# A change to a kernel

A Trainium2 kernel in raw Bass for eight cores. Each change is traced through the code before it is run; then its result is given, and at the end why.

## The inputs

From the reference program:

~~~python
kernel_name = 'mk_conv_seq_d2_conv_nchw64_778ff8'
_drawn_inputs = setup_inputs
def setup_inputs(seed: int = 0):
    np.random.seed(seed)
    _w = jnp.asarray
    def _rec_inputs():
        import jax
        import jax.numpy as jnp
        _gk = jax.random.key(seed)
        x = -0.0009438 + 1 * jax.random.normal(jax.random.fold_in(_gk, 1), (2, 64, 96, 96), jnp.float32)
        return x
    x = _rec_inputs()
    def _L0_conv_setup():
        import jax, jax.numpy as jnp
        import numpy as np
        B, C, IC, H, W = (2, 64, 32, 96, 96)
        key = jax.random.key(seed)
        ks = jax.random.split(key, 8)
        s_in = 1.0 / np.sqrt(C)
        s_ic = 1.0 / np.sqrt(IC)
        return {'x': jax.random.normal(ks[0], (B, C, H, W), dtype=jnp.float32), 'Wg': jax.random.uniform(ks[1], (IC, C), jnp.float32, -s_in, s_in), 'bg': jax.random.uniform(ks[2], (IC,), jnp.float32, -s_in, s_in), 'Wt': jax.random.uniform(ks[3], (IC, C), jnp.float32, -s_in, s_in), 'bt': jax.random.uniform(ks[4], (IC,), jnp.float32, -s_in, s_in), 'Wp': jax.random.uniform(ks[5], (IC, C), jnp.float32, -s_in, s_in), 'bp': jax.random.uniform(ks[6], (IC,), jnp.float32, -s_in, s_in), 'Wo': jax.random.uniform(ks[7], (C, IC), jnp.float32, -s_ic, s_ic), 'bo': jax.random.uniform(jax.random.fold_in(key, 9), (C,), jnp.float32, -s_ic, s_ic)}
    _L0_conv_all = _L0_conv_setup()
    _L0_conv_in = {k: v for k, v in _L0_conv_all.items() if k in ('Wg', 'bg', 'Wt', 'bt', 'Wp', 'bp', 'Wo', 'bo', )}
    del _L0_conv_all
    def _L1_conv_setup():
        import jax, jax.numpy as jnp
        import numpy as np
        key = jax.random.key(seed)
        ks = jax.random.split(key, 7)
        B, C, H, W = (4, 64, 64, 64)
        C8 = C // 8
        return {'x': jax.random.normal(ks[0], (B, C, H, W), dtype=jnp.float32), 'Wq': jax.random.normal(ks[1], (C8, C), dtype=jnp.float32) * 0.05, 'bq': jax.random.normal(ks[2], (C8,), dtype=jnp.float32) * 0.05, 'Wk': jax.random.normal(ks[3], (C8, C), dtype=jnp.float32) * 0.05, 'bk': jax.random.normal(ks[4], (C8,), dtype=jnp.float32) * 0.05, 'Wv': jax.random.normal(ks[5], (C, C), dtype=jnp.float32) * 0.05, 'bv': jax.random.normal(ks[6], (C,), dtype=jnp.float32) * 0.05}
    _L1_conv_all = _L1_conv_setup()
    _L1_conv_in = {k: v for k, v in _L1_conv_all.items() if k in ('Wq', 'bq', 'Wk', 'bk', 'Wv', 'bv', )}
    del _L1_conv_all
    return {
        "x": x,
        "L0_conv_Wg": _L0_conv_in["Wg"],
        "L0_conv_bg": _L0_conv_in["bg"],
        "L0_conv_Wt": _L0_conv_in["Wt"],
        "L0_conv_bt": _L0_conv_in["bt"],
        "L0_conv_Wp": _L0_conv_in["Wp"],
        "L0_conv_bp": _L0_conv_in["bp"],
        "L0_conv_Wo": _L0_conv_in["Wo"],
        "L0_conv_bo": _L0_conv_in["bo"],
        "L1_conv_Wq": _L1_conv_in["Wq"],
        "L1_conv_bq": _L1_conv_in["bq"],
        "L1_conv_Wk": _L1_conv_in["Wk"],
        "L1_conv_bk": _L1_conv_in["bk"],
        "L1_conv_Wv": _L1_conv_in["Wv"],
        "L1_conv_bv": _L1_conv_in["bv"],
    }
def setup_inputs(seed=0):
    import zlib
    import numpy as np
    out = dict(_drawn_inputs(seed))
    spreads = {}
    factors = {'L0_conv_bt': 4.802, 'L0_conv_bp': 8.0, 'L1_conv_bq': 8.0, 'L1_conv_bk': 8.0}
    for name, (base, spread) in spreads.items():
        noise = np.random.default_rng([zlib.crc32(name.encode()), seed]).standard_normal(out[name].shape)
        drawn = base * np.exp(spread * noise) if base else spread * noise
        out[name] = jnp.asarray(drawn.astype(out[name].dtype))
    for name, factor in factors.items():
        out[name] = (out[name] * factor).astype(out[name].dtype)
    return out
~~~

## The kernel

This version passes the check below. Parts that the changes do not touch are left out, as marked.

~~~python
from contextlib import ExitStack
import concourse.bass as bass
from concourse import mybir
F32 = mybir.dt.float32
F32R = mybir.dt.float32r
ALU = mybir.AluOpType
ACT = mybir.ActivationFunctionType
AX = mybir.AxisListType
CORES = 8
C = 64
D = 32
DQ = 8
BANK = 512
K = 128
P3 = 3 * D
W_T, W_P, W_QK = 0, 2 * P3, 4 * P3
W_G = W_QK + 4 * D
W_V = W_G + 2 * D
W_O = W_V + 2 * C
W_BG = W_O + 4 * C
W_BV = W_BG + D
W_BT = W_BV + C
W_BP, W_BQK, W_BO = W_BT + 1, W_BT + 2, W_BT + 3
W_LOW, W_BLOW = W_BT + 4, W_BT + 5
W_COLS = W_BT + 6
def attention_kernel(nc, x, wpack, out):
    H = x.shape[1]
    N = 2 * H
    OWN = out.shape[1]
    T = N // 128
    TH = T // 2
    CH = H // BANK
    assert H % BANK == 0 and N % 128 == 0
    PARTS = CH
    PW = H // PARTS
    AU = -(-H // (2 * BANK))
    AW = [H // (4 * AU) * 2 + 2 * (u < H % (4 * AU) // 4) for u in range(AU)]
    A_AT = [2 * sum(AW[:u]) for u in range(AU)]
    A_UNITS = T * AU
    A_LEAD = 3
    assert 2 * sum(AW) == H and max(AW) <= BANK
    UW = 3 * BANK
    THIRDS = N // (2 * UW)
    QW = UW // 4
    QZ = BANK - QW
    ZE = 4
    P_SLOTS = 4
    TT = T // THIRDS
    B_UNITS = THIRDS * T * 2
    assert THIRDS * 2 * UW == N
    X1 = H // QW
    X_SETS = X1 // 4
    X_SET = H // X_SETS
    VT = 4
    V_JOBS = TH // VT
    CHANGE = [("qk", 0), ("qk", 1), ("qk", 2), ("v", 0), *[("x1", k) for k in range(4, 8)], ("qk", 3), ("v", 1),
              ("x1", 8), ("x1", 9), ("qk", 4), ("x1", 10), ("qk", 5), ("x1", 11), ("qk", 6), ("qk", 7), ("v", 2),
              ("qk", 8), ("qk", 9), ("scores", 0), ("qk", 10), ("qk", 11)]
    QK_BANKS = 3
    V_EARLY = sum(name == "v" for name, _ in CHANGE)
    V_AFTER = {j: V_EARLY + j - 1 for j in range(1, 1 + V_JOBS - V_EARLY)}
    assert X1 == 12 and V_JOBS % V_EARLY == 0
    BLOCKS = N // BANK
    OWN_BLOCKS = OWN // BANK
    EXTRA = OWN - OWN_BLOCKS * BANK
# ... lines 66 to 69 left out
    CHUNKS = [first_a[:2], first_b[:2], [first_a[2], first_b[2]]] + [others[k:k + 2] for k in range(0, len(others), 2)]
    NJ = len(CHUNKS)
    OWN_CHUNKS = 3
    JW = 2 * BANK
    P_RING, X_RING = 3, 2
    GROUP = 4
    KEPT = 2 * GROUP
    PIECES = [(k, c) for k in range(OWN_BLOCKS) for c in range(2)]
    FILL_AT = ((1, 5), (1, 8), (2, 1), (2, 3))
    PW1 = BANK // 2
    FLUSH_AT = 7
    BUFFERS = 3
    SLOTS = []
    for t in range(T + 1):
        for j in range(NJ if t < T else 0):
            SLOTS.append(("scores", t, j))
            if j == FLUSH_AT and t and t % GROUP == 0:
                SLOTS.append(("flush", t // GROUP - 1, 0))
    SLOTS.append(("flush", T // GROUP - 1, 0))
    assert T % GROUP == 0
    ctx = ExitStack()
    with ctx:
        def sb(name, shape, dt=F32, stack=ctx):
            return stack.enter_context(nc.sbuf_tensor(name, shape, dt))
        def sem(name):
            return ctx.enter_context(nc.semaphore(name))
# ... lines 96 to 118 left out
                z_sb = sb("z_sb", [128, 2, QW], F32, pass_b)
                yn = sb("yn", [128, 2 * THIRDS, QW], F32, pass_b)
        with ExitStack() as l1:
            qk_hi = sb("qk_hi", [128, QK_BANKS, QW], F32R, l1)
            qk = sb("qk", [128, H], F32R, l1)
            vT = sb("vT", [128, T * C], F32, l1)
            p1 = sb("p1", [128, P_RING, 2, JW], F32, l1)
            p1_third = sb("p1_third", [128, X_RING, JW], F32, l1)
            p1_extra = sb("p1_extra", [128, KEPT, 2, EXTRA], F32, l1)
            vw = sb("vw", [128, KEPT, OWN_CHUNKS, C], F32, l1)
            stat = sb("stat", [128, 2, 4 * NJ + 3], F32, l1)
        ps = ctx.enter_context(nc.psum_tensor("ps", [128, 8, BANK], F32))
        warm_zero = sem("warm_zero")
        w_in, x_in = sem("w_in"), [sem(f"x_in{k}") for k in range(PARTS)]
# ... lines 133 to 142 left out
        q_zero, qk_mm, qk_hi_done, qk_done, k_in = (sem(n) for n in ("q_zero", "qk_mm", "qk_hi_done", "qk_done", "k_in"))
        q_in = [sem(f"q_in{k}") for k in range(X_SETS)]
        v_mm, v_out, v_done, last_vw_done = (sem(n) for n in ("v_mm", "v_out", "v_done", "last_vw_done"))
        t_mm, t_max, t_exp = sem("t_mm"), sem("t_max"), sem("t_exp")
        m_min, m_exp, m_sum, m_inv, vw_done = (sem(n) for n in ("m_min", "m_exp", "m_sum", "m_inv", "vw_done"))
        extra_kept, fill_mm, flush_mm, flush_added, own_added = (sem(n) for n in ("extra_kept", "fill_mm", "flush_mm", "flush_added", "own_added"))
        result_out = sem("result_out")
        jobs = [(name, c) for c in range(CH) for name in ("sum", "diff")]
        jobs[4:4] = [("theta", 0), ("theta", 1)]
        def job_bank(k):
            return (k - len(jobs)) % 8
        GT = 3
        BLOCK_UNITS = BANK // 128 * AU
        AT_UNIT = {}
# ... lines 157 to 165 left out
        A_ORDER = [("diff", 0)]
# ... lines 167 to 173 left out
        RING = [item for item in A_ORDER if item[0] != "sum"]
        LATE = [item for item in RING if item[0] in ("theta", "phi")]
        stacks = {"theta": (th, W_T, 1, W_BT), "phi": (ph, W_P, 2, W_BP)}
        def ring_banks(d):
            return ps[:, 4 * (d % 2) + 2:4 * (d % 2) + 4, :]
        def stack_weights(name, k):
            half = k // CH
            return w[:, stacks[name][1] + half * P3:stacks[name][1] + (half + 1) * P3]
        def block_of_x(k):
            return x_sb[:, k % CH * BANK:(k % CH + 1) * BANK]
        def split_target(name, c):
            if name in ("sum", "diff"):
                at = int(name == "diff") * H + c * BANK
                return psd[0:P3, at:at + BANK], 2, W_BP if name == "sum" else None
            dst, _, lo, bias = stacks[name]
            return dst[0:P3, c * BANK:(c + 1) * BANK], lo, bias
        def by_array(g):
            return g % (2 * T) // 2 % ZE == ZE - 1
        def unit(g):
            return ps[:, 3 * (g % 2):3 * (g % 2) + 3, :]
        def v_bank(k):
            return ps[:, 7 if k <= V_EARLY else 6 + (k - V_EARLY - 1) % 2, :]
        def buffer(r):
            return ps[:, 2 * (r % BUFFERS):2 * (r % BUFFERS) + 2, :]
        def count(r, kind):
            return sum(s[0] == kind for s in SLOTS[:r + 1])
        NM, SS, EE, ES, MIN, SUM, INV = 0, NJ, 2 * NJ, 3 * NJ, 4 * NJ, 4 * NJ + 1, 4 * NJ + 2
        block = ctx.enter_context(nc.Block())
        @block.sync
        def _(sp):
            sp.dma_start(w[:, :], wpack).then_inc(w_in, 16)
            for k in range(PARTS):
                sp.dma_start(x_sb[:, k * PW:(k + 1) * PW], x[:, k * PW:(k + 1) * PW]).then_inc(x_in[k], 16)
            for third in range(THIRDS):
                if third < THIRDS - 1:
                    sp.wait_ge(d_read, RING.index(("maxima", third)) + 1)
                else:
                    sp.wait_ge(nm_copied, 1)
                for k in range(2):
                    sp.dma_start(th[P3 + k:P3 + k + 1, third * TT * 128:(third + 1) * TT * 128].bitcast(F32)
                                 .rearrange("a (t n) -> a t n", n=128),
                                 nmT[:, third, k, :].bitcast(F32)).then_inc(nm_in[third], 16)
            def move(dst, group, at, end):
                h = group % 2
                return sp.dma_start(dst[0:D, h * H + at:h * H + end].bitcast(F32),
                                    qk[D * group:D * group + D, at:end].bitcast(F32))
            sp.wait_ge(q_zero, 1)
            for k in range(X_SETS):
                sp.wait_ge(qk_done, 4 * (k + 1))
                move(psd, 0, k * X_SET, (k + 1) * X_SET).then_inc(q_in[k], 16)
                move(psd, 1, k * X_SET, (k + 1) * X_SET).then_inc(q_in[k], 16)
                if k == 0:
                    move(th, 2, 0, X_SET).then_inc(q_in[k], 16)
            move(th, 2, X_SET, H).then_inc(k_in, 16)
            move(th, 3, 0, H).then_inc(k_in, 16)
            parts = [(k * BANK, (k + 1) * BANK, own_added, k + 1) for k in range(OWN_BLOCKS)]
            parts += [(OWN_BLOCKS * BANK, OWN, flush_added, T // GROUP)]
            for at, end, done, n in parts:
                sp.wait_ge(done, n)
                sp.dma_start(out[:, at:end], x_sb[:, at:end]).then_inc(result_out, 16)
            sp.wait_ge(result_out, 16 * len(parts))
        @block.tensor
        def _(pe):
# ... lines 237 to 241 left out
            for k, (name, c) in enumerate(jobs):
# ... lines 243 to 246 left out
                lhs = w_half[:, int(name == "diff"), :] if name in ("sum", "diff") else stack_weights(name, c)
                nc.tensor.matmul(ps[0:P3, job_bank(k), :], lhs, block_of_x(c), start=True, stop=True).then_inc(proj_mm, 1)
            pe.wait_ge(rest_zero, 2)
            def half_unit(k, g, banks):
                t, u = divmod(g, AU)
                for c in range(2):
                    col = A_AT[u] + c * AW[u]
                    mm = nc.tensor.matmul(banks[:, c, 0:AW[u]], th[:, t * 128:(t + 1) * 128],
                                          psd[:, k * H + col:k * H + col + AW[u]], start=True, stop=True)
                return mm
# ... lines 257 to 292 left out
            def scores0(g):
                third, i = divmod(g, 2 * T)
                t, h = divmod(i, 2)
                if i == 0:
                    pe.wait_ge(nm_in[third], 32)
                for c in range(3):
                    at = (third * 2 + h) * UW + c * BANK
                    mm = nc.tensor.matmul(unit(g)[:, c, :], ph[:, t * 128:(t + 1) * 128], th[:, at:at + BANK],
                                          start=True, stop=True)
                mm.then_inc(st_mm, 1)
# ... lines 303 to 329 left out
            def project_out(k):
                if k >= 4:
                    pe.wait_ge(x1_done, k - 3)
                pe.wait_ge(y_done, 2 * THIRDS - 2 + k // 4)
                for h in range(2):
                    mm = nc.tensor.matmul(ps[C * h:C * h + C, k % 4, 0:QW],
                                          w[:, W_O + C * (k % 4):W_O + C * (k % 4 + 1)],
                                          yn[:, THIRDS * h + k // 4, :], start=True, stop=True)
                mm.then_inc(wo_mm, 1)
# ... lines 339 to 360 left out
            def project_qk(k):
                if k >= QK_BANKS:
                    pe.wait_ge(qk_done, k - QK_BANKS + 1)
                pe.wait_ge(x1_done, k + 1)
                nc.tensor.matmul(ps[:, 4 + k % QK_BANKS, 0:QW], w[:, W_QK:W_QK + 4 * D],
                                 x_sb[:, k * QW:(k + 1) * QW], start=True, stop=True).then_inc(qk_mm, 1)
            def project_v(k):
                if k == V_EARLY + 1:
                    pe.wait_ge(qk_done, X1)
                elif k:
                    pe.wait_ge(v_out, k if k <= V_EARLY else k - 1)
                pe.wait_ge(x1_done, -(-(k + 1) * VT * 128 // QW))
                for t in range(VT):
                    mm = nc.tensor.matmul(v_bank(k)[:, t * 2 * C:(t + 1) * 2 * C],
                                          x_sb[:, (k * VT + t) * 128:(k * VT + t + 1) * 128],
                                          w[:, W_V:W_V + 2 * C], start=True, stop=True)
                mm.then_inc(v_mm, 1)
# ... lines 378 to 380 left out
            def scores1(r):
                _, t, j = SLOTS[r]
                if t == 0 and j in (0, 3, 6):
                    pe.wait_ge(q_in[j // 3], 16 * (3 if j == 0 else 2))
                for c in range(2):
                    at = CHUNKS[j][c] * BANK
                    mm = nc.tensor.matmul(buffer(r)[:, c, :], th[:, t * 128:(t + 1) * 128], psd[:, at:at + BANK],
                                          start=True, stop=True)
                mm.then_inc(t_mm, 1)
            for name, k in CHANGE:
                if name == "x1":
# ... lines 392 to 400 left out
            def fill(t, piece):
                k, c = PIECES[piece]
                if piece == 0:
                    pe.wait_ge(*((vw_done, t + 1) if t < T - 1 else (last_vw_done, 1)))
                for h in range(2):
                    mm = nc.tensor.matmul(ps[C * h:C * h + C, 6 + k, c * PW1:(c + 1) * PW1], vw[:, t % KEPT, h, :],
                                          p1[:, t % P_RING, h, k * BANK + c * PW1:k * BANK + (c + 1) * PW1],
                                          start=(t == 0 and c == 0), stop=(t == T - 1), skip_group_check=True)
                mm.then_inc(fill_mm, 1)
            for r, (kind, t, j) in enumerate(SLOTS):
                if r >= BUFFERS:
                    if SLOTS[r - BUFFERS][0] == "scores":
                        pe.wait_ge(t_exp, count(r - BUFFERS, "scores"))
                    else:
                        pe.wait_ge(flush_added, count(r - BUFFERS, "flush"))
                if kind == "flush":
                    if t == T // GROUP - 1:
                        for piece, (later, _) in enumerate(FILL_AT):
                            if later == 2:
                                fill(T - 2, piece)
                    pe.wait_ge(extra_kept, (t + 1) * GROUP)
                    for n in range(GROUP):
                        if t * GROUP + n == T - 1:
                            for piece in range(len(PIECES)):
                                fill(T - 1, piece)
                        at = (t * GROUP + n) % KEPT
                        for h in range(2):
                            mm = nc.tensor.matmul(buffer(r)[C * h:C * h + C, 0, 0:EXTRA], vw[:, at, 2, :],
                                                  p1_extra[:, at, h, :], start=(n == 0), stop=(n == GROUP - 1))
                    mm.then_inc(flush_mm, 1)
                    continue
                if t == 0 and j == 2:
# ... lines 433 to 435 left out
                if t == 1 and j == 0:
                    pe.wait_ge(k_in, 32)
                    pe.wait_ge(v_out, V_JOBS)
                if r:
                    scores1(r)
                for piece, (later, after) in enumerate(FILL_AT):
                    if t >= later and j == after:
                        fill(t - later, piece)
        @block.scalar
        def _(act):
            act.wait_ge(warm_zero, 1)
            nc.scalar.activation(warm_exp[:, :], warm[:, 0:1], ACT.Exp)
            act.wait_ge(w_in, 16)
            for k, (name, c) in enumerate(jobs):
                dst, _, bias = split_target(name, c)
                act.wait_ge(proj_mm, k + 1)
                if bias is None:
                    ins = nc.scalar.activation(dst, ps[0:P3, job_bank(k), :], ACT.Copy)
                else:
                    ins = nc.scalar.activation(dst, ps[0:P3, job_bank(k), :], ACT.Identity, bias=w[0:P3, bias:bias + 1])
                ins.then_inc(proj_hi, 1)
            def maxima_out(k, bank):
                return nc.scalar.activation(nmT[:, k], bank[0:TT, 0:256].rearrange("p (r n) -> p r n", r=2), ACT.Copy)
            for d, (name, k) in enumerate(RING):
                act.wait_ge(d_mm, d + 1)
                banks = ring_banks(d)
                if name == "diff":
# ... lines 463 to 480 left out
            def products_out(third):
                act.wait_ge(p_used, (third + 1) * 2 * T)
                nc.scalar.activation(yn[:, third * 2:third * 2 + 2, :], ps[:, 6:8, 0:QW], ACT.Copy).then_inc(y_copied, 1)
            def sums_out(third):
                act.wait_ge(z_mm, third + 1)
                if third:
                    act.wait_ge(y_done, 2 * third)
                nc.scalar.activation(z_sb[:, :, 0:QW - QZ], ps[:, 6:8, 0:QW - QZ], ACT.Copy)
                nc.scalar.activation(z_sb[:, :, QW - QZ:QW], ps[:, 6:8, QW:BANK], ACT.Copy).then_inc(z_copied, 1)
# ... lines 490 to 506 left out
            def qk_high(k):
                act.wait_ge(qk_mm, k + 1)
                if k >= QK_BANKS:
                    act.wait_ge(qk_done, k - QK_BANKS + 1)
                nc.scalar.activation(qk_hi[:, k % QK_BANKS, :], ps[:, 4 + k % QK_BANKS, 0:QW], ACT.Identity,
                                     bias=w[:, W_BLOW:W_BLOW + 1], scale=w[:, W_LOW:W_LOW + 1]).then_inc(qk_hi_done, 1)
            def v_copy(k):
                act.wait_ge(v_mm, k + 1)
                nc.scalar.activation(vT[:, :].rearrange("p (h t d) -> p h t d", h=2, d=C)[:, :, k * VT:(k + 1) * VT, :],
                                     v_bank(k).rearrange("p (t h d) -> p h t d", h=2, d=C), ACT.Copy).then_inc(v_out, 1)
            for name, k in CHANGE:
                if name == "qk":
                    qk_high(k)
                elif name == "v":
                    v_copy(k)
            def factors(t):
                st = stat[:, t % 2, :]
                act.wait_ge(m_min, t + 1)
                if t >= 2:
                    act.wait_ge(vw_done, t - 1)
                nc.scalar.activation(st[:, EE:EE + NJ], st[:, NM:NM + NJ], ACT.Exp,
                                     bias=st[:, MIN:MIN + 1], scale=-1.0).then_inc(m_exp, 1)
            for r, (kind, t, j) in enumerate(SLOTS):
                if kind == "flush":
                    continue
                st = stat[:, t % 2, :]
                if t and j == 0:
                    factors(t - 1)
                act.wait_ge(t_max, count(r, "scores"))
                if j == 0 and t >= 2:
                    act.wait_ge(m_sum, t - 1)
                scores = buffer(r).rearrange("p a n -> p (a n)")
                if j < 2:
                    if j == 0 and t >= P_RING:
                        act.wait_ge(fill_mm, len(PIECES) * (t - P_RING + 1))
                    to = p1[:, t % P_RING, j, :]
                elif j == 2:
                    if t >= X_RING:
                        act.wait_ge(extra_kept, t - X_RING + 1)
                    to = p1_third[:, t % X_RING, :]
                else:
                    to = scores
                nc.scalar.activation(to, scores, ACT.Exp, bias=st[:, NM + j:NM + j + 1],
                                     accum_out=st[:, SS + j:SS + j + 1]).then_inc(t_exp, 1)
                if t == 0 and j + 1 in V_AFTER:
                    v_copy(V_AFTER[j + 1])
            factors(T - 1)
        @block.vector
        def _(dve):
            nc.vector.memset(warm[:, :], 0.0).then_inc(warm_zero, 1)
            dve.wait_ge(w_in, 16)
            for h in range(2):
                r = slice(C * h, C * h + C)
# ... lines 560 to 563 left out
            for k, (name, c) in enumerate(jobs):
                dst, lo, bias = split_target(name, c)
                r = slice(D * lo, D * lo + D)
                dve.wait_ge(proj_hi, k + 1)
                if bias is None:
                    ins = nc.vector.tensor_tensor(dst[r, :], ps[r, job_bank(k), :], dst[r, :].bitcast(F32), ALU.subtract)
# ... lines 570 to 574 left out
            def maxima(k):
                cols = slice(k * TT, (k + 1) * TT)
                dve.wait_ge(s_max, AU * TT * (k + 1))
                nc.vector.tensor_reduce(negmax[:, cols], part[:, cols, :], AX.X, ALU.max, negate=True).then_inc(nm_done, 1)
                dve.wait_ge(nm_done, k + 1)
                nc.vector.tensor_copy(nmh[:, cols], negmax[:, cols]).then_inc(nm_hi, 1)
                dve.wait_ge(nm_hi, k + 1)
                nc.vector.tensor_tensor(nml[:, cols], negmax[:, cols], nmh[:, cols].bitcast(F32), ALU.subtract)\
                    .then_inc(nm_lo, 1)
# ... lines 584 to 594 left out
            def normalise(third, u):
                n = 2 * third + u + 1
                dve.wait_ge(z_copied, third + 1)
                dve.wait_ge(y_copied, third + 1)
                nc.vector.reciprocal(z_sb[:, u, :], z_sb[:, u, :]).then_inc(z_inv, 1)
                dve.wait_ge(z_inv, n)
                y = yn[:, third * 2 + u, :]
                nc.vector.tensor_tensor(y, y, z_sb[:, u, :], ALU.mult).then_inc(y_done, 1)
            for g in range(B_UNITS):
                third, i = divmod(g, 2 * T)
                if third and i in (4, 6):
                    normalise(third - 1, i // 2 - 2)
                dve.wait_ge(p_exp, g + 1)
                n = QW - QZ if by_array(g) else QW
                mine = p0[:, g % P_SLOTS, :].rearrange("p (q n) -> p q n", q=4)[:, :, 0:n]
                total = psum_p[:, third % 2, g % 2, :, 0:n]
                if i < 2:
                    if third >= 2:
                        dve.wait_ge(z_mm, third - 1)
                    nc.vector.tensor_copy(total, mine).then_inc(p_summed, 1)
                else:
                    dve.wait_ge(p_summed, g - 1)
                    nc.vector.tensor_tensor(total, mine, total, ALU.add).then_inc(p_summed, 1)
            def add_x(k):
                dve.wait_ge(wo_mm, k + 1)
                xs = x_sb[:, k * QW:(k + 1) * QW]
                nc.vector.scalar_tensor_tensor(out=xs, in0=ps[:, k % 4, 0:QW], scalar=w[:, W_BO:W_BO + 1],
                                               in1=xs, op0=ALU.add, op1=ALU.add).then_inc(x1_done, 1)
            def chunk_max(r):
                _, t, j = SLOTS[r]
                dve.wait_ge(t_mm, count(r, "scores"))
                nc.vector.tensor_reduce(stat[:, t % 2, NM + j:NM + j + 1], buffer(r).rearrange("p a n -> p (a n)"),
                                        AX.X, ALU.max, negate=True).then_inc(t_max, 1)
            def qk_split(k):
                dve.wait_ge(qk_hi_done, k + 1)
                nc.vector.scalar_tensor_tensor(
                    out=qk[:, k * QW:(k + 1) * QW], in0=ps[:, 4 + k % QK_BANKS, 0:QW], scalar=w[:, W_BQK:W_BQK + 1],
                    in1=qk_hi[:, k % QK_BANKS, :].bitcast(F32), op0=ALU.add, op1=ALU.subtract).then_inc(qk_done, 1)
            for k in range(4):
                add_x(k)
# ... lines 635 to 645 left out
                qk_split(k)
                if k == 9:
                    chunk_max(0)
            def inverse(t):
                st = stat[:, t % 2, :]
                dve.wait_ge(m_exp, t + 1)
                dve.wait_ge(t_exp, (t + 1) * NJ)
                nc.vector.tensor_tensor_reduce(out=st[:, ES:ES + NJ], in0=st[:, EE:EE + NJ], in1=st[:, SS:SS + NJ],
                                               scale=1.0, scalar=0.0, op0=ALU.mult, op1=ALU.add,
                                               accum_out=st[:, SUM:SUM + 1]).then_inc(m_sum, 1)
                dve.wait_ge(m_sum, t + 1)
                if t >= 2:
                    dve.wait_ge(vw_done, t - 1)
                nc.vector.reciprocal(st[:, INV:INV + 1], st[:, SUM:SUM + 1]).then_inc(m_inv, 1)
            def weigh_last_v():
                st = stat[:, (T - 1) % 2, :]
                dve.wait_ge(m_inv, T)
                dve.wait_ge(v_done, V_JOBS // V_EARLY)
                for j in range(OWN_CHUNKS):
                    ins = nc.vector.tensor_scalar(vw[:, (T - 1) % KEPT, j, :], vT[:, (T - 1) * C:T * C],
                                                  st[:, EE + j:EE + j + 1], st[:, INV:INV + 1], ALU.mult, ALU.mult)
                ins.then_inc(last_vw_done, 1)
            def add_own(k):
                dve.wait_ge(fill_mm, len(PIECES) * (T - 1) + 2 * (k + 1))
                xs = x_sb[:, k * BANK:(k + 1) * BANK]
                nc.vector.tensor_tensor(xs, ps[:, 6 + k, :], xs, ALU.add).then_inc(own_added, 1)
            for r, (kind, t, j) in enumerate(SLOTS):
                if kind == "flush":
                    if t == T // GROUP - 1:
                        inverse(T - 1)
                        weigh_last_v()
                        for k in range(OWN_BLOCKS):
                            add_own(k)
                    dve.wait_ge(flush_mm, t + 1)
                    if t:
                        dve.wait_ge(flush_added, t)
                    xs = x_sb[:, OWN_BLOCKS * BANK:OWN]
                    nc.vector.tensor_tensor(xs, buffer(r)[:, 0, 0:EXTRA], xs, ALU.add).then_inc(flush_added, 1)
                    continue
                st = stat[:, t % 2, :]
                if r:
                    chunk_max(r)
                if j == NJ - 1:
                    dve.wait_ge(t_max, (t + 1) * NJ)
                    nc.vector.tensor_reduce(st[:, MIN:MIN + 1], st[:, NM:NM + NJ], AX.X, ALU.min).then_inc(m_min, 1)
                if t and j == 1:
                    inverse(t - 1)
        @block.gpsimd
        def _(pool):
            for rest in (psd, th, ph):
                nc.gpsimd.memset(rest[P3:K].bitcast(F32), 0.0).then_inc(rest_zero, 1)
            pool.wait_ge(rest_zero, 3)
            nc.gpsimd.memset(ph[P3:P3 + 2, :].bitcast(F32), 1.0).then_inc(ones_rows, 1)
            pool.wait_ge(ones_rows, 1)
            nc.gpsimd.memset(ones[:, :], 1.0).then_inc(ones_done, 1)
            pool.wait_ge(ones_done, 1)
            nc.gpsimd.memset(ident[:, :], 0.0).then_inc(id_zero, 1)
            pool.wait_ge(id_zero, 1)
            nc.gpsimd.affine_select(out=ident[:, :], in_=ident[:, :], compare_op=ALU.not_equal, fill=1.0, base=0,
                                    pattern=[[-1, 128]], channel_multiplier=1).then_inc(ident_done, 1)
            pool.wait_ge(ident_done, 1)
            for n, (name, k) in enumerate(LATE):
                dst, _, lo, _ = stacks[name]
                cols = slice(k * BANK, (k + 1) * BANK)
                pool.wait_ge(d_read, RING.index((name, k)) + 1)
                if n:
                    pool.wait_ge(late_lo, n)
                nc.gpsimd.tensor_copy(dst[0:P3, cols], raw[:, n % 2, :]).then_inc(late_hi, 1)
                to = dst[D * lo:D * lo + D, cols]
                pool.wait_ge(late_hi, n + 1)
                nc.gpsimd.tensor_tensor(to, raw[D * lo:D * lo + D, n % 2, :],
                                        to.bitcast(F32), ALU.subtract).then_inc(late_lo, 1)
            pool.wait_ge(d_read, RING.index(("g", TH - GT)) + 1)
            pool.wait_ge(late_lo, len(LATE))
            tiles = gT[:, :].rearrange("p (t d) -> p t d", d=D)
            nc.gpsimd.tensor_tensor(tiles, tiles, w[:, W_BG:W_BG + D].unsqueeze(1).broadcast_to((128, T, D)), ALU.add)\
                .then_inc(g_done, 1)
            pool.wait_ge(s_max, A_UNITS)
            pool.wait_ge(g_done, 1)
            nc.gpsimd.memset(psd[0:P3].bitcast(F32), 0.0).then_inc(q_zero, 1)
            def weigh_v(t):
                st = stat[:, t % 2, :]
                pool.wait_ge(m_inv, t + 1)
                for j in range(OWN_CHUNKS):
                    ins = nc.gpsimd.tensor_scalar(vw[:, t % KEPT, j, :], vT[:, t * C:(t + 1) * C],
                                                  st[:, EE + j:EE + j + 1], st[:, INV:INV + 1], ALU.mult, ALU.mult)
                ins.then_inc(vw_done, 1)
            for k in range(0, V_JOBS, V_EARLY):
                pool.wait_ge(v_out, k + V_EARLY)
                part_of_v = vT[:, :].rearrange("p (h t d) -> p h t d", h=2, d=C)[:, :, k * VT:(k + V_EARLY) * VT, :]
                nc.gpsimd.tensor_tensor(part_of_v, part_of_v, w[:, W_BV:W_BV + C].unsqueeze(1).unsqueeze(1)
                                        .broadcast_to((128, 2, V_EARLY * VT, C)), ALU.add).then_inc(v_done, 1)
            pool.wait_ge(v_done, V_JOBS // V_EARLY)
            for t in range(T):
                if t >= KEPT:
                    pool.wait_ge(flush_mm, t // GROUP - 1)
                if t:
                    weigh_v(t - 1)
                pool.wait_ge(t_exp, t * NJ + OWN_CHUNKS)
                nc.gpsimd.tensor_copy(p1_extra[:, t % KEPT, :, :],
                                      p1_third[:, t % X_RING, :].rearrange("p (h n) -> p h n", h=2)[:, :, 0:EXTRA])\
                    .then_inc(extra_kept, 1)
def pack_weights(Wg, bg, Wt, bt, Wp, bp, Wo, bo, Wq, bq, Wk, bk, Wv, bv):
    import numpy as np
# ... lines 750 to 758 left out
        for at, W, b, low in ((D * half, Wq, bq, 1), (D * (2 + half), Wk, bk, 2)):
# ... lines 760 to 774 left out
def kernel(**inputs):
# ... lines 776 to 779 left out
    B, _, HH, WW = a["x"].shape
    N = HH * WW
# ... lines 782 to 795 left out
    aps = [nc.dram_tensor(n, v.shape, mybir.dt.from_np(v.dtype), kind="ExternalInput").ap() for n, v in maps[0].items()]
    out = nc.dram_tensor("out", (2 * C, own // 2), F32, kind="ExternalOutput").ap()
# ... lines 798 to 803 left out
~~~

## The check

Each version is built for the chip and then run in the instruction-level simulator with its race detector on. The run must end, and the outputs must be finite and agree with the reference within bounds. A version can fail by a data race, a semaphore race, a deadlock, NaN or inf, wrong values, a read of memory that it has not written, or a refusal by the build. The simulator fills memory that was never written with NaN and refuses most reads of bytes that still belong to an earlier tile.

## Change 1, to the kernel above

~~~diff
--- before.py
+++ after.py
@@ -71,22 +71,35 @@
     NJ = len(CHUNKS)
     OWN_CHUNKS = 3
     JW = 2 * BANK
-    P_RING, X_RING = 3, 2
-    GROUP = 4
-    KEPT = 2 * GROUP
+    X_RING = 2
+    P_EARLY, P_LATE = 2, 4
+    P_RING = P_EARLY + P_LATE
+    KEPT = 12
     PIECES = [(k, c) for k in range(OWN_BLOCKS) for c in range(2)]
-    FILL_AT = ((1, 5), (1, 8), (2, 1), (2, 3))
     PW1 = BANK // 2
-    FLUSH_AT = 7
     BUFFERS = 3
+    GT1 = 4
+    GROUPS = [range(t, t + GT1) for t in range(0, T - GT1, GT1)] + [range(T - 4, T - 2), range(T - 2, T - 1), range(T - 1, T)]
+    NG = len(GROUPS)
+    GROUP_OF = {t: i for i, tiles in enumerate(GROUPS) for t in tiles}
+    assert T % GT1 == 0 and KEPT % GT1 == 0
+    FLUSHES = [range(t, t + 8) for t in range(0, T - 8, 8)] + [range(T - 8, T - 2), range(T - 2, T)]
+    NF = len(FLUSHES)
+    FLUSH_OF = {t: i for i, tiles in enumerate(FLUSHES) for t in tiles}
+    FLUSH_AFTER = {(tiles.stop + 1, 7 if tiles.stop < T - 2 else 4): i for i, tiles in enumerate(FLUSHES[:-1])}
+    FILL_AFTER = {}
+    for tiles in GROUPS[:-1]:
+        for n, t in enumerate(tiles):
+            for piece in range(len(PIECES)):
+                at = (tiles.stop + n, 5 + piece) if n == 0 else (tiles.stop + n, piece + (piece if tiles.stop + n < T - 1 else 0))
+                FILL_AFTER[at] = (t, piece)
     SLOTS = []
-    for t in range(T + 1):
-        for j in range(NJ if t < T else 0):
+    for t in range(T):
+        for j in range(NJ):
             SLOTS.append(("scores", t, j))
-            if j == FLUSH_AT and t and t % GROUP == 0:
-                SLOTS.append(("flush", t // GROUP - 1, 0))
-    SLOTS.append(("flush", T // GROUP - 1, 0))
-    assert T % GROUP == 0
+            if (t, j) in FLUSH_AFTER:
+                SLOTS.append(("flush", FLUSH_AFTER[t, j], 0))
+    SLOTS.append(("flush", NF - 1, 0))
     ctx = ExitStack()
     with ctx:
         def sb(name, shape, dt=F32, stack=ctx):
@@ -119,14 +132,24 @@
                 z_sb = sb("z_sb", [128, 2, QW], F32, pass_b)
                 yn = sb("yn", [128, 2 * THIRDS, QW], F32, pass_b)
         with ExitStack() as l1:
-            qk_hi = sb("qk_hi", [128, QK_BANKS, QW], F32R, l1)
-            qk = sb("qk", [128, H], F32R, l1)
             vT = sb("vT", [128, T * C], F32, l1)
-            p1 = sb("p1", [128, P_RING, 2, JW], F32, l1)
+            p1_early = sb("p1_early", [128, P_EARLY, 2, JW], F32, l1)
             p1_third = sb("p1_third", [128, X_RING, JW], F32, l1)
             p1_extra = sb("p1_extra", [128, KEPT, 2, EXTRA], F32, l1)
             vw = sb("vw", [128, KEPT, OWN_CHUNKS, C], F32, l1)
-            stat = sb("stat", [128, 2, 4 * NJ + 3], F32, l1)
+            negm = sb("negm", [128, 2, GT1, NJ], F32, l1)
+            ssum = sb("ssum", [128, 2, GT1, NJ], F32, l1)
+            factor = sb("factor", [128, 2, GT1, NJ], F32, l1)
+            scaled = sb("scaled", [128, 2, GT1, NJ], F32, l1)
+            least = sb("least", [128, 2, GT1], F32, l1)
+            total = sb("total", [128, 2, GT1], F32, l1)
+            inv = sb("inv", [128, 2, GT1], F32, l1)
+            weight = sb("weight", [128, GT1, OWN_CHUNKS], F32, l1)
+            with ExitStack() as change:
+                qk_hi = sb("qk_hi", [128, QK_BANKS, QW], F32R, change)
+                qk = sb("qk", [128, H], F32R, change)
+            with ExitStack() as steady:
+                p1_late = sb("p1_late", [128, P_LATE, 2, JW], F32, steady)
         ps = ctx.enter_context(nc.psum_tensor("ps", [128, 8, BANK], F32))
         warm_zero = sem("warm_zero")
         w_in, x_in = sem("w_in"), [sem(f"x_in{k}") for k in range(PARTS)]
@@ -144,7 +167,8 @@
         q_in = [sem(f"q_in{k}") for k in range(X_SETS)]
         v_mm, v_out, v_done, last_vw_done = (sem(n) for n in ("v_mm", "v_out", "v_done", "last_vw_done"))
         t_mm, t_max, t_exp = sem("t_mm"), sem("t_max"), sem("t_exp")
-        m_min, m_exp, m_sum, m_inv, vw_done = (sem(n) for n in ("m_min", "m_exp", "m_sum", "m_inv", "vw_done"))
+        m_min, m_diff, m_exp, m_scaled = (sem(n) for n in ("m_min", "m_diff", "m_exp", "m_scaled"))
+        m_sum, m_inv, m_weight, vw_done = (sem(n) for n in ("m_sum", "m_inv", "m_weight", "vw_done"))
         extra_kept, fill_mm, flush_mm, flush_added, own_added = (sem(n) for n in ("extra_kept", "fill_mm", "flush_mm", "flush_added", "own_added"))
         result_out = sem("result_out")
         jobs = [(name, c) for c in range(CH) for name in ("sum", "diff")]
@@ -197,7 +221,10 @@
             return ps[:, 2 * (r % BUFFERS):2 * (r % BUFFERS) + 2, :]
         def count(r, kind):
             return sum(s[0] == kind for s in SLOTS[:r + 1])
-        NM, SS, EE, ES, MIN, SUM, INV = 0, NJ, 2 * NJ, 3 * NJ, 4 * NJ, 4 * NJ + 1, 4 * NJ + 2
+        def place(t):
+            return GROUP_OF[t] % 2, t - GROUPS[GROUP_OF[t]].start
+        def p1(t):
+            return p1_early[:, t % P_RING] if t % P_RING < P_EARLY else p1_late[:, t % P_RING - P_EARLY]
         block = ctx.enter_context(nc.Block())
         @block.sync
         def _(sp):
@@ -227,7 +254,7 @@
             move(th, 2, X_SET, H).then_inc(k_in, 16)
             move(th, 3, 0, H).then_inc(k_in, 16)
             parts = [(k * BANK, (k + 1) * BANK, own_added, k + 1) for k in range(OWN_BLOCKS)]
-            parts += [(OWN_BLOCKS * BANK, OWN, flush_added, T // GROUP)]
+            parts += [(OWN_BLOCKS * BANK, OWN, flush_added, NF)]
             for at, end, done, n in parts:
                 sp.wait_ge(done, n)
                 sp.dma_start(out[:, at:end], x_sb[:, at:end]).then_inc(result_out, 16)
@@ -401,10 +428,10 @@
             def fill(t, piece):
                 k, c = PIECES[piece]
                 if piece == 0:
-                    pe.wait_ge(*((vw_done, t + 1) if t < T - 1 else (last_vw_done, 1)))
+                    pe.wait_ge(*((vw_done, GROUP_OF[t] + 1) if t < T - 1 else (last_vw_done, 1)))
                 for h in range(2):
                     mm = nc.tensor.matmul(ps[C * h:C * h + C, 6 + k, c * PW1:(c + 1) * PW1], vw[:, t % KEPT, h, :],
-                                          p1[:, t % P_RING, h, k * BANK + c * PW1:k * BANK + (c + 1) * PW1],
+                                          p1(t)[:, h, k * BANK + c * PW1:k * BANK + (c + 1) * PW1],
                                           start=(t == 0 and c == 0), stop=(t == T - 1), skip_group_check=True)
                 mm.then_inc(fill_mm, 1)
             for r, (kind, t, j) in enumerate(SLOTS):
@@ -414,19 +441,17 @@
                     else:
                         pe.wait_ge(flush_added, count(r - BUFFERS, "flush"))
                 if kind == "flush":
-                    if t == T // GROUP - 1:
-                        for piece, (later, _) in enumerate(FILL_AT):
-                            if later == 2:
-                                fill(T - 2, piece)
-                    pe.wait_ge(extra_kept, (t + 1) * GROUP)
-                    for n in range(GROUP):
-                        if t * GROUP + n == T - 1:
+                    tiles = FLUSHES[t]
+                    pe.wait_ge(extra_kept, tiles.stop)
+                    pe.wait_ge(vw_done, GROUP_OF[min(tiles.stop, T - 1) - 1] + 1)
+                    for n in tiles:
+                        if n == T - 1:
                             for piece in range(len(PIECES)):
                                 fill(T - 1, piece)
-                        at = (t * GROUP + n) % KEPT
                         for h in range(2):
-                            mm = nc.tensor.matmul(buffer(r)[C * h:C * h + C, 0, 0:EXTRA], vw[:, at, 2, :],
-                                                  p1_extra[:, at, h, :], start=(n == 0), stop=(n == GROUP - 1))
+                            mm = nc.tensor.matmul(buffer(r)[C * h:C * h + C, 0, 0:EXTRA], vw[:, n % KEPT, 2, :],
+                                                  p1_extra[:, n % KEPT, h, :], start=(n == tiles.start),
+                                                  stop=(n == tiles.stop - 1))
                     mm.then_inc(flush_mm, 1)
                     continue
                 if t == 0 and j == 2:
@@ -438,9 +463,8 @@
                     pe.wait_ge(v_out, V_JOBS)
                 if r:
                     scores1(r)
-                for piece, (later, after) in enumerate(FILL_AT):
-                    if t >= later and j == after:
-                        fill(t - later, piece)
+                if (t, j) in FILL_AFTER:
+                    fill(*FILL_AFTER[t, j])
         @block.scalar
         def _(act):
             act.wait_ge(warm_zero, 1)
@@ -519,38 +543,43 @@
                     qk_high(k)
                 elif name == "v":
                     v_copy(k)
-            def factors(t):
-                st = stat[:, t % 2, :]
-                act.wait_ge(m_min, t + 1)
-                if t >= 2:
-                    act.wait_ge(vw_done, t - 1)
-                nc.scalar.activation(st[:, EE:EE + NJ], st[:, NM:NM + NJ], ACT.Exp,
-                                     bias=st[:, MIN:MIN + 1], scale=-1.0).then_inc(m_exp, 1)
+            def factors(i):
+                act.wait_ge(m_diff, i + 1)
+                f = factor[:, i % 2, 0:len(GROUPS[i]), :]
+                nc.scalar.activation(f, f, ACT.Exp).then_inc(m_exp, 1)
+            def last_factors():
+                s = (NG - 1) % 2
+                act.wait_ge(m_min, NG)
+                act.wait_ge(vw_done, NG - 2)
+                nc.scalar.activation(factor[:, s, 0, :], negm[:, s, 0, :], ACT.Exp, bias=least[:, s, 0:1], scale=-1.0)\
+                    .then_inc(m_exp, 1)
             for r, (kind, t, j) in enumerate(SLOTS):
                 if kind == "flush":
                     continue
-                st = stat[:, t % 2, :]
-                if t and j == 0:
-                    factors(t - 1)
+                s, n = place(t)
+                if t and j == 0 and n == 0:
+                    factors(GROUP_OF[t] - 1)
+                    if GROUP_OF[t] >= 2:
+                        act.wait_ge(m_scaled, GROUP_OF[t] - 1)
                 act.wait_ge(t_max, count(r, "scores"))
-                if j == 0 and t >= 2:
-                    act.wait_ge(m_sum, t - 1)
                 scores = buffer(r).rearrange("p a n -> p (a n)")
                 if j < 2:
+                    if j == 0 and t == P_EARLY:
+                        act.wait_ge(k_in, 32)
                     if j == 0 and t >= P_RING:
                         act.wait_ge(fill_mm, len(PIECES) * (t - P_RING + 1))
-                    to = p1[:, t % P_RING, j, :]
+                    to = p1(t)[:, j, :]
                 elif j == 2:
                     if t >= X_RING:
                         act.wait_ge(extra_kept, t - X_RING + 1)
                     to = p1_third[:, t % X_RING, :]
                 else:
                     to = scores
-                nc.scalar.activation(to, scores, ACT.Exp, bias=st[:, NM + j:NM + j + 1],
-                                     accum_out=st[:, SS + j:SS + j + 1]).then_inc(t_exp, 1)
+                nc.scalar.activation(to, scores, ACT.Exp, bias=negm[:, s, n, j:j + 1],
+                                     accum_out=ssum[:, s, n, j:j + 1]).then_inc(t_exp, 1)
                 if t == 0 and j + 1 in V_AFTER:
                     v_copy(V_AFTER[j + 1])
-            factors(T - 1)
+            last_factors()
         @block.vector
         def _(dve):
             nc.vector.memset(warm[:, :], 0.0).then_inc(warm_zero, 1)
@@ -622,8 +651,9 @@
                                                in1=xs, op0=ALU.add, op1=ALU.add).then_inc(x1_done, 1)
             def chunk_max(r):
                 _, t, j = SLOTS[r]
+                s, n = place(t)
                 dve.wait_ge(t_mm, count(r, "scores"))
-                nc.vector.tensor_reduce(stat[:, t % 2, NM + j:NM + j + 1], buffer(r).rearrange("p a n -> p (a n)"),
+                nc.vector.tensor_reduce(negm[:, s, n, j:j + 1], buffer(r).rearrange("p a n -> p (a n)"),
                                         AX.X, ALU.max, negate=True).then_inc(t_max, 1)
             def qk_split(k):
                 dve.wait_ge(qk_hi_done, k + 1)
@@ -646,24 +676,36 @@
                 qk_split(k)
                 if k == 9:
                     chunk_max(0)
-            def inverse(t):
-                st = stat[:, t % 2, :]
-                dve.wait_ge(m_exp, t + 1)
-                dve.wait_ge(t_exp, (t + 1) * NJ)
-                nc.vector.tensor_tensor_reduce(out=st[:, ES:ES + NJ], in0=st[:, EE:EE + NJ], in1=st[:, SS:SS + NJ],
+            def group_min(i):
+                n = len(GROUPS[i])
+                dve.wait_ge(t_max, GROUPS[i].stop * NJ)
+                nc.vector.tensor_reduce(least[:, i % 2, 0:n], negm[:, i % 2, 0:n, :], AX.X, ALU.min).then_inc(m_min, 1)
+            def invert(i):
+                n = len(GROUPS[i])
+                dve.wait_ge(m_sum, i + 1)
+                if i >= 2:
+                    dve.wait_ge(vw_done, i - 1)
+                nc.vector.reciprocal(inv[:, i % 2, 0:n], total[:, i % 2, 0:n]).then_inc(m_inv, 1)
+            def inverse(i):
+                n = len(GROUPS[i])
+                dve.wait_ge(m_scaled, i + 1)
+                nc.vector.tensor_reduce(total[:, i % 2, 0:n], scaled[:, i % 2, 0:n, :], AX.X, ALU.add).then_inc(m_sum, 1)
+                invert(i)
+            def last_inverse():
+                s = (NG - 1) % 2
+                dve.wait_ge(m_exp, NG)
+                dve.wait_ge(t_exp, T * NJ)
+                nc.vector.tensor_tensor_reduce(out=scaled[:, s, 0, :], in0=factor[:, s, 0, :], in1=ssum[:, s, 0, :],
                                                scale=1.0, scalar=0.0, op0=ALU.mult, op1=ALU.add,
-                                               accum_out=st[:, SUM:SUM + 1]).then_inc(m_sum, 1)
-                dve.wait_ge(m_sum, t + 1)
-                if t >= 2:
-                    dve.wait_ge(vw_done, t - 1)
-                nc.vector.reciprocal(st[:, INV:INV + 1], st[:, SUM:SUM + 1]).then_inc(m_inv, 1)
+                                               accum_out=total[:, s, 0:1]).then_inc(m_sum, 1)
+                invert(NG - 1)
             def weigh_last_v():
-                st = stat[:, (T - 1) % 2, :]
-                dve.wait_ge(m_inv, T)
+                s = (NG - 1) % 2
+                dve.wait_ge(m_inv, NG)
                 dve.wait_ge(v_done, V_JOBS // V_EARLY)
                 for j in range(OWN_CHUNKS):
                     ins = nc.vector.tensor_scalar(vw[:, (T - 1) % KEPT, j, :], vT[:, (T - 1) * C:T * C],
-                                                  st[:, EE + j:EE + j + 1], st[:, INV:INV + 1], ALU.mult, ALU.mult)
+                                                  factor[:, s, 0, j:j + 1], inv[:, s, 0:1], ALU.mult, ALU.mult)
                 ins.then_inc(last_vw_done, 1)
             def add_own(k):
                 dve.wait_ge(fill_mm, len(PIECES) * (T - 1) + 2 * (k + 1))
@@ -671,8 +713,8 @@
                 nc.vector.tensor_tensor(xs, ps[:, 6 + k, :], xs, ALU.add).then_inc(own_added, 1)
             for r, (kind, t, j) in enumerate(SLOTS):
                 if kind == "flush":
-                    if t == T // GROUP - 1:
-                        inverse(T - 1)
+                    if t == NF - 1:
+                        last_inverse()
                         weigh_last_v()
                         for k in range(OWN_BLOCKS):
                             add_own(k)
@@ -682,14 +724,13 @@
                     xs = x_sb[:, OWN_BLOCKS * BANK:OWN]
                     nc.vector.tensor_tensor(xs, buffer(r)[:, 0, 0:EXTRA], xs, ALU.add).then_inc(flush_added, 1)
                     continue
-                st = stat[:, t % 2, :]
+                _, n = place(t)
                 if r:
                     chunk_max(r)
-                if j == NJ - 1:
-                    dve.wait_ge(t_max, (t + 1) * NJ)
-                    nc.vector.tensor_reduce(st[:, MIN:MIN + 1], st[:, NM:NM + NJ], AX.X, ALU.min).then_inc(m_min, 1)
-                if t and j == 1:
-                    inverse(t - 1)
+                if j == NJ - 1 and t == GROUPS[GROUP_OF[t]].stop - 1:
+                    group_min(GROUP_OF[t])
+                if t and j == 1 and n == 0:
+                    inverse(GROUP_OF[t] - 1)
         @block.gpsimd
         def _(pool):
             for rest in (psd, th, ph):
@@ -723,13 +764,37 @@
             pool.wait_ge(s_max, A_UNITS)
             pool.wait_ge(g_done, 1)
             nc.gpsimd.memset(psd[0:P3].bitcast(F32), 0.0).then_inc(q_zero, 1)
-            def weigh_v(t):
-                st = stat[:, t % 2, :]
-                pool.wait_ge(m_inv, t + 1)
-                for j in range(OWN_CHUNKS):
-                    ins = nc.gpsimd.tensor_scalar(vw[:, t % KEPT, j, :], vT[:, t * C:(t + 1) * C],
-                                                  st[:, EE + j:EE + j + 1], st[:, INV:INV + 1], ALU.mult, ALU.mult)
-                ins.then_inc(vw_done, 1)
+            def differences(i):
+                n, s = len(GROUPS[i]), i % 2
+                pool.wait_ge(m_min, i + 1)
+                if i >= 2:
+                    pool.wait_ge(vw_done, i - 1)
+                nc.gpsimd.tensor_tensor(factor[:, s, 0:n, :], least[:, s, 0:n].unsqueeze(2).broadcast_to((128, n, NJ)),
+                                        negm[:, s, 0:n, :], ALU.subtract).then_inc(m_diff, 1)
+            def scale_sums(i):
+                n, s = len(GROUPS[i]), i % 2
+                pool.wait_ge(m_exp, i + 1)
+                pool.wait_ge(t_exp, GROUPS[i].stop * NJ)
+                nc.gpsimd.tensor_tensor(scaled[:, s, 0:n, :], factor[:, s, 0:n, :], ssum[:, s, 0:n, :], ALU.mult)\
+                    .then_inc(m_scaled, 1)
+            def weigh_v(i):
+                tiles = GROUPS[i]
+                n, s, at = len(tiles), i % 2, tiles.start % KEPT
+                pool.wait_ge(m_inv, i + 1)
+                if i:
+                    pool.wait_ge(vw_done, i)
+                nc.gpsimd.tensor_tensor(weight[:, 0:n, :], factor[:, s, 0:n, 0:OWN_CHUNKS],
+                                        inv[:, s, 0:n].unsqueeze(2).broadcast_to((128, n, OWN_CHUNKS)), ALU.mult)\
+                    .then_inc(m_weight, 1)
+                pool.wait_ge(m_weight, i + 1)
+                if tiles.start >= KEPT:
+                    pool.wait_ge(flush_mm, FLUSH_OF[tiles.stop - 1 - KEPT] + 1)
+                    pool.wait_ge(fill_mm, len(PIECES) * (tiles.stop - KEPT))
+                nc.gpsimd.tensor_tensor(
+                    vw[:, at:at + n, :, :],
+                    vT[:, tiles.start * C:tiles.stop * C].rearrange("p (t d) -> p t d", d=C).unsqueeze(2)
+                    .broadcast_to((128, n, OWN_CHUNKS, C)),
+                    weight[:, 0:n, :].unsqueeze(3).broadcast_to((128, n, OWN_CHUNKS, C)), ALU.mult).then_inc(vw_done, 1)
             for k in range(0, V_JOBS, V_EARLY):
                 pool.wait_ge(v_out, k + V_EARLY)
                 part_of_v = vT[:, :].rearrange("p (h t d) -> p h t d", h=2, d=C)[:, :, k * VT:(k + V_EARLY) * VT, :]
@@ -737,10 +802,13 @@
                                         .broadcast_to((128, 2, V_EARLY * VT, C)), ALU.add).then_inc(v_done, 1)
             pool.wait_ge(v_done, V_JOBS // V_EARLY)
             for t in range(T):
+                i = GROUP_OF[t]
+                if t and t == GROUPS[i].start:
+                    differences(i - 1)
+                    scale_sums(i - 1)
+                    weigh_v(i - 1)
                 if t >= KEPT:
-                    pool.wait_ge(flush_mm, t // GROUP - 1)
-                if t:
-                    weigh_v(t - 1)
+                    pool.wait_ge(flush_mm, FLUSH_OF[t - KEPT] + 1)
                 pool.wait_ge(t_exp, t * NJ + OWN_CHUNKS)
                 nc.gpsimd.tensor_copy(p1_extra[:, t % KEPT, :, :],
                                       p1_third[:, t % X_RING, :].rearrange("p (h n) -> p h n", h=2)[:, :, 0:EXTRA])\
~~~

### Trace

1. Hunks in order.
- Constants: `P_RING` becomes 6 (`P_EARLY` 2, `P_LATE` 4), `KEPT` 12; `FILL_AT`, `GROUP` and `FLUSH_AT` go; `GROUPS`, `FLUSHES`, `FLUSH_AFTER` and `FILL_AFTER` arrive; `SLOTS` is rebuilt.
- Allocation: `stat` is split into `negm`, `ssum`, `factor`, `scaled`, `least`, `total`, `inv`, `weight`; `qk_hi` and `qk` share space with `p1_late`.
- Semaphores: `m_diff`, `m_scaled`, `m_weight` added.
- `place` and `p1` helpers; sync waits `flush_added` for `NF`.
- Tensor: `fill` and flush are driven by the new tables.
- Scalar: `factors` per group, `last_factors`, a `k_in` wait.
- Vector: `group_min`, `inverse`, `last_inverse`.
- GpSimd: `differences`, `scale_sums`, grouped `weigh_v`.

2. Sizes. `X1 == 12` with QW = 384 gives H = 4608, N = 9216, T = 72, 18 blocks and NJ = 9. The old four-entry `FILL_AT`, indexed as pieces, agrees with OWN_BLOCKS = 2 and four `PIECES`.

3. `GROUPS`: `range(0, T - GT1, GT1)` is 0, 4, ..., 64, so 17 groups of four, the last being 64..67. Then come 68..69, 70 and 71, so NG = 20. `FLUSHES`: eight of eight tiles (0..63), then 64..69 and 70..71, so NF = 10. `FLUSH_AFTER` keys are (9,7), (17,7), ..., (65,7) and (71,4). All are distinct and inside the loop, so every flush except the final one gets its slot there, and the final one is appended.

4. Is the shared space ordered? `p1_late` is first written at t = 2. There `act.wait_ge(k_in, 32)` covers both final moves out of `qk`. The earlier moves count `q_in`, which PE waits for at t = 0 before the scores that lead through `t_mm` and `t_max` to this write. The reads of `qk_hi` precede those maxima on DVE and raise `qk_done`, which sync waits for before the moves. The lines about layer 0's allocation are left out, so its overlap with the reordered buffers cannot be examined.

5. Parity buffers, group i against i+2. `negm`: DVE passes `inverse(i)`, which waits `m_scaled` i+1, before it writes group i+2. `scale_sums(i)` waits `t_exp` for the whole group, and `m_exp`, which follows `m_diff`. Both the bias reads and the subtract are therefore finished. `ssum`: ACT waits `m_scaled` to `GROUP_OF[t] - 1`, which is i+1. `factor`: `differences` waits `vw_done` i-1, the weighing of group i-2. `last_factors` waits `vw_done` 18, which is group 17, the same parity as 19. `inv` has the `vw_done` wait in `invert`. `scaled` is protected because GpSimd already waited `m_inv` of group i-2. No open pair appears.

6. Rings of `vw`, `p1_extra` and `p1`. Group 3 (12..15) waits `flush_mm` 1, from slot (9,7), and `fill_mm` 16. Group 17 takes `vw` slots 8..9, group 18 slot 10, the last tile slot 11: no wrap inside an access. `p1_extra` at t = 20 waits `flush_mm` 2, issued at (17,7). `p1` at t = 6 waits `fill_mm` 4, available after (4,8). At t = 10 it needs 20, so tile 4's four fills, placed at (8,5..8), must be issued; they are. These waits have producers ahead of them on PE.

7. Operand legality: the new GpSimd operations read and write SBUF only, and the Trainium skill's PSUM page bars GpSimd from PSUM alone. The widest weighing has partitions plus three free dimensions, with zero-step broadcasts on inputs.

8. Does `FILL_AFTER` hold every fill? It is a dictionary keyed on (t, j), so repeated keys matter. Group 0 (stop 4): tile 0 at (4,5..8); tiles 1, 2 and 3 at t = 5, 6, 7 with j = 0, 2, 4, 6. Group 1 begins at t = 8. A middle group, 32..35 with stop 36, uses t = 36..39, and the next starts at 40. Regular groups do not meet.

9. The short groups have shorter spans. Group 16 (64..67, stop 68):
- tile 64 at (68,5..8);
- tile 65 at (69,0/2/4/6);
- tile 66 at (70,0/2/4/6);
- tile 67 at (71,0..3), since t = 71 is not below T - 1.

Group 17 (68..69, stop 70):
- tile 68 at (70,5..8);
- tile 69 at (71,0..3).

Group 18 (tile 70, stop 71) uses (71,5..8).

Key (70,6) is first (66, piece 3), then replaced by (68, piece 1). Keys (71,0..3) first hold tile 67's four pieces, then tile 69's. Five fills vanish.

10. Is another place making them up? In the PE loop only `fill(*FILL_AFTER[t, j])` and the `n == T - 1` branch of the flush call `fill`. The old explicit loop for `T - 2` is gone. So tile 67 loses all four of its fill pieces and tile 66 loses a piece.

11. Count `fill_mm`. Tiles 0..70 should give 71 × 4 = 284; the table holds 279. The last flush adds four for tile 71, so the semaphore stops at 283. `add_own(0)` waits `len(PIECES) * (T - 1) + 2 * (k + 1)` = 284 + 2 = 286, and `add_own(1)` waits 288. Neither is reachable.

12. Does an earlier count stop the run first? ACT's largest ring wait is 4 × (71 - 5) = 264. By the end of t = 69, tiles 0..65 give exactly 264. GpSimd's largest fill wait is 4 × (71 - 12) = 236. Flush 8 at (71,4) needs `vw_done` 18; the last needs 19, from `weigh_v(18)`, whose `m_inv` 19 comes at (71,1). These all pass, so PE gets through the final flush: `fill(T - 1, 0)` waits `last_vw_done`, raised by `weigh_last_v` ahead of `add_own`.

13. At the end DVE stands at `fill_mm` 286 while PE has finished. `own_added` stays 0, so sync stands at `sp.wait_ge(done, n)` for the first output part. No engine can raise `fill_mm` further.

14. Weighing: the dropped fills would also make values wrong, but the stranded wait comes before any output is written. No printed line shows a race, and the left-out allocation lines leave a small doubt there. The shortage of increments is certain on every schedule, so the forecast is a hang: DVE waits for `fill_mm` 286 against a final 283.

Verdict before the run: it deadlocks (chance of passing: 2 in 100).

### Result

The version read memory that it had not written, or went out of bounds.

~~~text
RuntimeError: Attempt to read data for sbuf tensor p1_late (id: 43) accessed memory that's potentially conflicting with
  - psum_p (line 106, 
~~~

## Trying a fix

The message, cut after `psum_p (line 106,`, says that a read through `p1_late` met bytes conflicting with `psum_p`. The change names its `[128, 2, GT1]` buffer `total`, but the vector block already assigns `total = psum_p[...]` in its `B_UNITS` loop. Inside that block `inverse`, `invert` and `last_inverse` therefore resolve `total` to the last `psum_p` view. Their sums go to layer 0's bytes, likely under `p1_late`, after ACT wrote tiles there and before `fill` reads them. A distinct name must reach all four printed uses; renaming the new buffer leaves pass B alone. Steps 9 to 11 found a second fault: `FILL_AFTER` drops five fills, leaving `fill_mm` at 283 against 286. Lists under each key keep every fill.

~~~diff
--- before.py
+++ after.py
@@ -93,5 +93,5 @@
             for piece in range(len(PIECES)):
                 at = (tiles.stop + n, 5 + piece) if n == 0 else (tiles.stop + n, piece + (piece if tiles.stop + n < T - 1 else 0))
-                FILL_AFTER[at] = (t, piece)
+                FILL_AFTER.setdefault(at, []).append((t, piece))
     SLOTS = []
     for t in range(T):
@@ -143,5 +143,5 @@
             scaled = sb("scaled", [128, 2, GT1, NJ], F32, l1)
             least = sb("least", [128, 2, GT1], F32, l1)
-            total = sb("total", [128, 2, GT1], F32, l1)
+            group_total = sb("group_total", [128, 2, GT1], F32, l1)
             inv = sb("inv", [128, 2, GT1], F32, l1)
             weight = sb("weight", [128, GT1, OWN_CHUNKS], F32, l1)
@@ -464,6 +464,6 @@
                 if r:
                     scores1(r)
-                if (t, j) in FILL_AFTER:
-                    fill(*FILL_AFTER[t, j])
+                for item in FILL_AFTER.get((t, j), ()):
+                    fill(*item)
         @block.scalar
         def _(act):
@@ -686,9 +686,9 @@
                 if i >= 2:
                     dve.wait_ge(vw_done, i - 1)
-                nc.vector.reciprocal(inv[:, i % 2, 0:n], total[:, i % 2, 0:n]).then_inc(m_inv, 1)
+                nc.vector.reciprocal(inv[:, i % 2, 0:n], group_total[:, i % 2, 0:n]).then_inc(m_inv, 1)
             def inverse(i):
                 n = len(GROUPS[i])
                 dve.wait_ge(m_scaled, i + 1)
-                nc.vector.tensor_reduce(total[:, i % 2, 0:n], scaled[:, i % 2, 0:n, :], AX.X, ALU.add).then_inc(m_sum, 1)
+                nc.vector.tensor_reduce(group_total[:, i % 2, 0:n], scaled[:, i % 2, 0:n, :], AX.X, ALU.add).then_inc(m_sum, 1)
                 invert(i)
             def last_inverse():
@@ -698,5 +698,5 @@
                 nc.vector.tensor_tensor_reduce(out=scaled[:, s, 0, :], in0=factor[:, s, 0, :], in1=ssum[:, s, 0, :],
                                                scale=1.0, scalar=0.0, op0=ALU.mult, op1=ALU.add,
-                                               accum_out=total[:, s, 0:1]).then_inc(m_sum, 1)
+                                               accum_out=group_total[:, s, 0:1]).then_inc(m_sum, 1)
                 invert(NG - 1)
             def weigh_last_v():
~~~

The sums now land in their own buffer, so no DVE write reaches `psum_p` in layer 1. All 284 fills of tiles 0 to 70 are issued, and the last flush raises `fill_mm` to 288, which both `add_own` waits need. Some late fills leave tile order, but ACT's largest wait is 264, reached before any of them. The buffer's size is unchanged. The remaining risk is the overlap of the reordered buffers with layer 0, whose allocation is left out. Chance of passing: 85 in 100.

The patched version passed the check.

The simulator run confirms both repairs together, and neither hunk alone; the patched version was not run on a chip. The allocation of `psum_p` is left out of the print, so that its bytes lie under `p1_late` rests on the message. It cures the name clash and issues every fill, keeping the change; two pieces now share (70, 6) and each of (71, 0) to (71, 3). "All four printed uses" is one declaration and three uses, and `add_own(0)` needs 286, only `add_own(1)` 288. Renaming the `B_UNITS` local would also do.

## Why change 1 failed

Python's scoping decides the case: a name assigned anywhere in a function is local to all of it, and nested helpers resolve to that local. Before the change the sums went to `stat`'s `SUM` column, so the layer-0 assignment was harmless. A chip would be harmed: the code overwrites live `p1` values (not run).

The second fault follows from a Python dictionary keeping one value per key, while a count wait needs every increment it counts.

The trace in hindsight. Step 5 is false. It closed the parity buffers with "No open pair appears" while `total` was never traced, and so left unasked whether `total[:, i % 2, 0:n]` names the new tensor. Step 4 then missed that layer 0's memory is still written after `p1_late` takes over, and step 14's "No printed line shows a race" rested on the same omission.

Steps 9 to 13 recount the lost fills correctly. That hang comes only at the last flush, long after the first `fill` from `p1_late`, so ranking it first was wrong. The failing run stopped earlier, so the hang was never seen.

To carry over. When a change adds a buffer under a short name such as `total`, search each engine function that uses it for an assignment to the same name. In Python such an assignment shadows the buffer for every nested helper, and a matching shape hides it from the build.
